# A change to a kernel

A Trainium2 kernel in raw Bass. Each change is traced through the code before it is run; then its result is given, and at the end why.

## The inputs

The reference program's inputs, by name, type and shape:

~~~text
x: float32 [2048, 128]
adj: float32 [2048, 2048]
L0_gnn_W_proj: float32 [128, 128]
L0_gnn_b_proj: float32 [128]
L0_gnn_W_gcn: float32 [128, 128]
L0_gnn_b_gcn: float32 [128]
L0_ffn_Wg: float32 [128, 8]
L0_ffn_bg: float32 [8]
L0_ffn_bias: float32 [8]
L0_ffn_W1: float32 [8, 128, 256]
L0_ffn_b1: float32 [8, 256]
L0_ffn_W2: float32 [8, 256, 128]
L0_ffn_b2: float32 [8, 128]
L1_gnn_w: float32 [128, 128]
L1_ffn_ln1_w: float32 [128]
L1_ffn_ln2_w: float32 [128]
L1_ffn_wq: float32 [128, 128]
L1_ffn_wk: float32 [64, 128]
L1_ffn_wv: float32 [64, 128]
L1_ffn_wo: float32 [128, 128]
L1_ffn_router_w: float32 [8, 128]
L1_ffn_w1: float32 [8, 341, 128]
L1_ffn_w2: float32 [8, 128, 341]
L1_ffn_w3: float32 [8, 341, 128]
~~~

## The kernel

This version passes the check below. Parts that the changes do not touch are left out, as marked.

~~~python
from contextlib import ExitStack
import concourse.bass as bass
from concourse import mybir
F32 = mybir.dt.float32
F16 = mybir.dt.float16
BF16 = mybir.dt.bfloat16
I32 = mybir.dt.int32
ALU = mybir.AluOpType
ACT = mybir.ActivationFunctionType
AX_X = mybir.AxisListType.X
P = 128
T = 2048
D = 128
NT = T // P
CW = 512
NC = T // CW
TPC = CW // P
# ... lines 18 to 25 left out
E1 = 8
H1 = 341
KS1 = [(0, 128), (128, 128), (256, 85)]
# ... lines 29 to 32 left out
SLOTS = (2 * T + E1 * (P - 1)) // P
IDS = ((0, FIRST), (FIRST, SLOTS))
OPEN_END = 2 * EARLY + E1
BLOCKS = E1 * NT
# ... lines 37 to 43 stand in the diff
SX = 32.0
SW = 256.0
SH = 8.0
SQ = 8.0
class Chain:
# ... lines 49 to 60 left out
    def turn_ends(self, per):
        assert self.here == per, (self.here, per)
# ... lines 63 to 66 left out
def program(nc, x_in, adj_t, adj_in, w_proj, b_proj, w_gcn, b_gcn, f0_wg, f0_bg, f0_bias, f0_w1, f0_b1,
            f0_w2, f0_b2, g1_w, ln1, ln2, wq, wk, wv, wo, w_router, f1_w1, f1_w2, f1_w3, cos_t, sin_t, out):
    with ExitStack() as ctx:
# ... lines 70 to 73 left out
        A = sb("A", [P, NT, T])
        x = sb("x", [P, NT, D])
        xn = sb("xn", [P, NT, D])
        G = sb("G", [P, NT, D])
# ... lines 78 to 87 left out
        wg16 = sb("wg16", [P, 2, 8], F16)
        gbias = sb("gbias", [P, 2, 8])
        b2_sb = sb("b2_sb", [8, D])
# ... lines 91 to 146 left out
        watt = R[:, o:o + 456].bitcast(F16).rearrange("p (s n) -> p s n", s=2)
        WQ, WQR, WK, WKR, WV, WR = 0, 128, 256, 320, 384, 448
        o += 456
        A16 = A[:, :, :].bitcast(F16)
        KQ = 3 * HD
        def slot(c, j, n=1):
            return A[:, j:j + n, CW * c:CW * c + CW]
        def half(c, j, k):
            return A16[:, j, 2 * CW * c + CW * k:2 * CW * c + CW * k + CW]
# ... lines 156 to 159 left out
        def values(t, kv):
            o = CW * (t // TPC) + NKV * HD * (t % TPC) + HD * kv
            return A[:, 3, o:o + HD]
        def q16(c, part):
            return half(c, 4, part)
        def k16(c, part):
            return half(c, 5, part)[0:NKV * HD]
        rope = slot(0, 6, 6)
        yT = A[:, 0, :].rearrange("p (c t) -> p c t", c=NC)
        o_sb = [A[:, 1, CW * c:CW * c + CW] for c in range(NC)]
        d_sb = [A[:, j, CW * c:CW * c + CW] for c, j in ((1, 14), (1, 15), (0, 14), (3, 15))]
        squares = A[:, 14, 0:CW].rearrange("p (t d) -> p t d", t=TPC)
        Pb = slot(3, 6, 8).rearrange("p (b h) t -> p b h t", b=2)
        THREE_FROM = 3 * TPC
        def probabilities(n, pair):
            b = n % 2 if n < THREE_FROM else n % 3
            if b == 2:
                return A[:, 4 + pair, 0:2 * CW].rearrange("p (h t) -> p h t", h=2)
# ... lines 178 to 182 left out
        pm = A[:, 15, o:o + NH * TPC * NC].rearrange("p (h q b) -> p h q b", h=NH, q=TPC)
        o += NH * TPC * NC
        m32 = A[:, 15, o:o + 16].rearrange("p (h q) -> p h q", h=NH)
        o = 4 * T + 848
        ident_b = R[:, o:o + 64].bitcast(BF16)
        ident_h = R[:, o + 64:o + 128].bitcast(F16)
        mask_ts = R[:, o + 128:o + 192].bitcast(BF16)
        mask_st = R[:, o + 192:o + 256].bitcast(BF16)
# ... lines 191 to 201 stand in the diff
        def row_of(which, t):
            return (second_rows if which else first_rows)[:, t, :]
        G_flat = G[:, :, :].rearrange("p t d -> p (t d)")
        HOMES = [(15, G_flat), (6, A[:, 4, T - 6 * RW:]), (4, A[:, 5, T - 4 * RW:]), (14, R[:, ROWS_AT:])]
        homes = [home[:, RW * n:RW * n + RW] for count, home in HOMES for n in range(count)]
        assert WSPLIT // 2 <= T - 6 * RW and len(homes) == SLOTS and ROWS_AT + HOMES[-1][0] * RW <= 4 * T
        XB = 6
        BATCHES = (1, 2, 3, 3, 4, 4, 1, 3, 4, 4, 4, 4, 2)
        ENDS = [sum(BATCHES[:b + 1]) for b in range(len(BATCHES))]
        assert ENDS[5] == FIRST and ENDS[-1] == SLOTS
        batch_of = [b for b, count in enumerate(BATCHES) for _ in range(count)]
        def slot_rows(n):
            return homes[n]
        def loaded_target(n):
            return slot_rows(n)[:, D + 1:D + 2].bitcast(I32)
        def loaded_targets(n, count):
            first = 0
            for size, home in HOMES:
                if first <= n < first + size:
                    assert n + count <= first + size
                    rows = home[:, RW * (n - first):RW * (n - first + count)].rearrange("p (s w) -> p s w", w=RW)
# ... lines 223 to 229 stand in the diff
        def slot_out(n):
            return A[:, n // 16, P * (n % 16):P * (n % 16) + P]
        def pair_rows(c):
            n = OPEN_END - NC - 1 + c
            assert SLOTS - WB <= n < OPEN_END
            return A[:, 6 + n % WB, 0:2 * CW]
        def free_cols(c, a, n):
            return A[:, 3, CW * c + CW // 2 + a:CW * c + CW // 2 + a + n]
# ... lines 238 to 245 left out
        many, pos_i = [v.bitcast(F16) for v in many], [v.bitcast(I32) for v in pos_i]
# ... lines 247 to 251 left out
        block_f, block_i = ids_of(table(0, 0, SLOTS)), ids_of(table(0, 40, SLOTS).bitcast(I32))
        o = 4 * T + 848 + 512
        lower_h, ones_h = R[:, o:o + 64].bitcast(F16), R[:, o + 64:o + 128].bitcast(F16)
        upto = R[:, o + 128:o + 192].rearrange("p (a b) -> p a b", b=E1)
        slot_no = R[0:1, o + 192:o + 192 + SLOTS]
        filled, touched = R[0:1, o + 256:o + 256 + EARLY], R[0:1, o + 272:o + 272 + NT]
        expert_no, region = R[:, o + 288:o + 296], R[:, o + 296:o + 304]
        scratch = A[0:1, 14, 2 * CW + H1 + 1:2 * CW + H1 + 1 + (SLOTS - FIRST) * 3 * E1]
        empty_rows = xn[:, :, :].rearrange("p t d -> p (t d)")[:, 0:EMPTY_ROWS * RW].rearrange("p (b w) -> p b w", w=RW)
        spare, target = R[:, o + 304:o + 304 + SLOTS].bitcast(I32), R[:, o + 344:o + 344 + SLOTS].bitcast(I32)
        assert o + 384 <= 5 * T
        xT16 = xT[:, :].bitcast(F16)
        xT16 = xT[:, :].bitcast(F16)
        lg1 = R[:, 2 * NT * RW:2 * NT * RW + 10 * NT * 8].rearrange("p (n t e) -> p n t e", n=10, e=8)
# ... lines 266 to 272 stand in the diff
        s_small = sem("small_loaded")
        s_A = [sem(f"adj_tile_{j}_loaded") for j in range(NT)]
        s_const = sem("constants_made")
# ... lines 276 to 369 left out
        s_x4 = sem("attention_added")
# ... lines 371 to 378 left out
        s_whi = sem("expert1_weights_high")
        s_wlo = sem("expert1_weights_low")
# ... lines 381 to 383 left out
        s_hh = sem("hidden1_ready")
        s_ghi = sem("hidden1_high")
        s_glo = sem("hidden1_low")
        s_y1 = sem("expert1_output")
# ... lines 388 to 391 left out
        s_yc = sem("slot_output_copied")
# ... lines 393 to 406 left out
        s_wst, s_pair = s_x[0:2], [None, *s_ld0, s_x[3], s_attw]
# ... lines 408 to 418 left out
        before = {(0, 0): [("w", 3)],
                  (0, 1): [("v", 2), ("qa", 2), ("qb", 2), ("qsum", 2)],
                  (0, 2): [("qlow", 2), ("ka", 2), ("kb", 2), ("ksum", 2)],
                  (0, 3): [("klow", 2)],
                  (1, 0): [("qa", 3), ("qb", 3), ("qsum", 3)],
                  (1, 1): [("qlow", 3), ("ka", 3), ("kb", 3), ("ksum", 3)],
# ... lines 425 to 445 left out
        for c in range(NC):
# ... lines 447 to 450 left out
            for turn, step in enumerate(own):
# ... lines 452 to 464 left out
        TILES = [slice(0, GTS[0]), slice(GTS[0], EARLY), slice(EARLY, NT)]
        DIRECT = (1, 1, 2)
        pool_steps = []
        for c in range(NC):
            mine = [n for n, step in enumerate(steps) if step[0] == c]
            pool_steps += mine[:-DIRECT[c]] if c < NC - 1 else []
        sum_no = {n: 2 * k for k, n in enumerate(pool_steps)}
# ... lines 472 to 480 left out
        X_BANK, GATE_BANK, UP_BANK, Y_BANK = 6, 0, 2, 4
        def x_bank(n):
# ... lines 483 to 492 stand in the diff
        STEPS_AT = {2 + n: ends for n, ends in enumerate(zip(STEP_BOUNDS, STEP_BOUNDS[1:]))}
        block = ctx.enter_context(nc.Block())
# ... lines 495 to 514 left out
        flat0 = lambda v, s: v[:, s].rearrange("p k d -> p (k d)")
# ... lines 516 to 521 left out
        def _(sp):
            for g in range(NC):
                w = slice(TPC * g, TPC * g + TPC)
# ... lines 525 to 536 left out
            for j in range(NT):
                sp.dma_start(A[:, j, :], adj_t[j]).then_inc(s_A[j], 16)
                for i in ROWS_BEHIND.get(j, ()):
                    load_rows(i)
            def load_expert0(s, e):
                sp.dma_start(st_w1[:, s, :], f0_w1[bass.ds(e, 1), :, :].rearrange("a p h -> (a p) h")).then_inc(s_ld0[s], 16)
                sp.dma_start(st_w2[:, s, :, :], f0_w2[bass.ds(e, 1), :, :, :].rearrange("a p k d -> (a p) k d")).then_inc(s_ld0[s], 16)
                sp.dma_start(st_b1[:, s, :], f0_b1[bass.ds(e, 1), :, :].rearrange("a p k -> (a p) k")).then_inc(s_ld0[s], 16)
            with many_entries(sp):
                sp.dma_start(a_row, adj_in[0]).then_inc(g_load, 16)
                with sp.Fori(1, NT) as i:
                    sp.wait_ge(g_sq, i)
                    sp.dma_start(a_row, adj_in[bass.ds(i, 1), :, :].rearrange("a p t -> (a p) t")).then_inc(g_load, 16)
# ... lines 550 to 573 left out
            def load_expert1(s, e):
                sp.dma_start(v13[:, s, 0, :], f1_w1[bass.ds(e, 1), :, :].rearrange("a p h -> (a p) h")).then_inc(s_ld1[s], 16)
                sp.dma_start(v13[:, s, 1, :], f1_w3[bass.ds(e, 1), :, :].rearrange("a p h -> (a p) h")).then_inc(s_ld1[s], 16)
                sp.dma_start(v2[:, s, 0:2, :], f1_w2[bass.ds(e, 1), 0:2 * P, :].rearrange("a (k p) d -> (a p) k d", p=P)
                             ).then_inc(s_ld1[s], 16)
                sp.dma_start(v2[0:KS1[2][1], s, 2, :], f1_w2[bass.ds(e, 1), 2 * P:H1, :].rearrange("a p d -> (a p) d")
                             ).then_inc(s_ld1[s], 16)
            def stack(c, of_queries):
# ... lines 582 to 584 left out
                for n, part in enumerate(order):
                    for j in range(pairs):
                        sp.dma_start(A16[HD * n:HD * n + HD, first + j, 2 * CW * c:2 * CW * c + 2 * CW],
                                     src(c, part)[2 * HD * j:2 * HD * (j + 1)]).then_inc(s_stack[c], 16)
            def stack_row_max(c):
                sp.wait_ge(s_negT, c + 1)
                for j in range(NH // 2):
                    row = A16[KQ:KQ + 1, j, 2 * CW * c:2 * CW * c + 2 * CW]
                    sp.dma_start(row, neg_rows[2 * TPC * j:2 * TPC * (j + 1), c, :]
                                 ).then_inc(s_nrow[j], 16)
            def store_split(e):
                sp.wait_ge(s_wlo, e + 1)
                sp.dma_start(w_split[e], split1[:, e % 2]).then_inc(s_wst[e % 2], 16)
                if e + 2 < E1:
                    load_expert1(e % 2, e + 2)
            for c in range(2):
                stack(c, True)
                stack(c, False)
            stack_row_max(0)
# ... lines 604 to 614 left out
            store_split(3)
            store_split(4)
            stack_row_max(2)
            stack_row_max(3)
            for e in (5, 6, 7):
                store_split(e)
            sp.dma_start(w_split[E1], split1[:, (E1 - 1) % 2]).then_inc(s_wst[(E1 - 1) % 2], 16)
            place = {}
            def read_blocks(b):
                g = 0 if ENDS[b] <= FIRST else 1
                o = ENDS[b] - BATCHES[b]
                i = o - IDS[g][0]
                if i == 0:
                    sp.wait_ge(s_route, BLOCKS_KNOWN[g])
                _, places = nc.values_load_multi_w_load_instructions(block_i[g][0:1, i:i + BATCHES[b]], (mybir.EngineType.SP,),
                                                                     min_val=0, max_val=BLOCKS, skip_runtime_bounds_check_because=CLAMPED)
                for n, v in zip(range(o, ENDS[b]), places):
                    place[n] = v
# ... lines 633 to 639 stand in the diff
                g = 0 if ENDS[b] <= FIRST else 1
                o = ENDS[b] - BATCHES[b]
                if b >= XB:
# ... lines 643 to 645 left out
                for n in range(o, ENDS[b]):
                    sp.dma_start(slot_rows(n), blocks_in[bass.ds(place[n], 1), :, :].rearrange("a p w -> (a p) w")
# ... lines 648 to 652 left out
            def load_pairs_of_tile(q):
                t = TPC * (NC - 1) + q
                sp.dma_start(pair_rows(NC - 1)[:, 2 * D * q:2 * D * q + 2 * D],
# ... lines 656 to 658 left out
            for s in range(2):
                sp.wait_ge(s_wst[s], AGAIN + 16 * (E1 // 2 + s))
# ... lines 661 to 675 left out
            for n in range(WB, FIRST):
# ... lines 677 to 686 left out
            for n in range(ENDS[-2], SLOTS):
# ... lines 688 to 691 left out
            sp.wait_ge(s_scat[1], 16 * (SLOTS - OPEN_END))
# ... lines 693 to 699 left out
        def _(pool):
# ... lines 701 to 730 left out
            def split_expert0(s, count, free):
# ... lines 732 to 739 left out
                pool.tensor_tensor(w1l[:, s], st_w1[:, s], w1h[:, s], ALU.subtract).then_inc(s_w1s, 1)
                chain(times(flat0(w2h, s), flat0(st_w2, s), 1))
                pool.tensor_tensor(w2l[:, s], st_w2[:, s], w2h[:, s], ALU.subtract).then_inc(s_w2, 1)
# ... lines 743 to 765 left out
            for g in range(NC):
                w = slice(TPC * g, TPC * g + TPC)
# ... lines 768 to 782 left out
            pool.iota(slot_no, pattern=[[1, SLOTS]], base=0, **whole)
            pool.iota(spare, pattern=[[P, SLOTS]], base=2 * T, channel_multiplier=1).then_inc(s_made, 1)
            def rows_root(g):
                w = slice(TPC * g, TPC * g + TPC)
# ... lines 787 to 792 left out
                last.then_inc(s_mc, 1)
                pool.wait_ge(s_mc, g + 2)
            def low_weights(e):
# ... lines 796 to 802 stand in the diff
                for pair in range(2):
                    last = pool.memset(head_sums(c, pair), 0.0)
# ... lines 805 to 815 left out
            def router_root(g):
                w = slice(TPC * g, TPC * g + TPC)
# ... lines 818 to 823 left out
            def residual(g):
                w = slice(TPC * g, TPC * g + TPC)
                flat = lambda v: v[:, w, :].rearrange("p a d -> p (a d)")
                pool.tensor_tensor(flat(x), flat(x), flat(xn), ALU.add).then_inc(s_x4, 1)
            for g in range(NC - 1):
                rows_root(g)
            chain(pool.tensor_scalar(factor[:, 3:4], cols[:, 3:4], SW, None, ALU.mult))
            pool.wait_ge(s_agg1, NC)
            pool.memset(v2[:, :, 2, :], 0.0).then_inc(s_made, 1)
            for n in pool_steps:
# ... lines 834 to 845 left out
                if (c, turn) == (1, 2):
                    pool.wait_ge(s_hn, NC)
                    pool.wait_ge(s_kr, NC)
                    for which, rows in enumerate((first_rows, second_rows)):
                        last = pool.iota(rows[:, :, D + 1].bitcast(I32), pattern=[[2 * P, NT]], base=which, channel_multiplier=2)
                    last.then_inc(s_made, 1)
            def scatter_rows(g, t, which):
                late = int(g == GROUPS - 1)
# ... lines 854 to 862 stand in the diff
                pool.indirect_dma_start(out=slots_out[:, :],
                                        out_offset=bass.IndirectOffsetOnAxis(ap=loaded_target(n) if n < FIRST else target[:, n:n + 1], axis=0),
                                        in_=slot_out(n), in_offset=None,
                                        bounds_check=2 * T + SLOTS * P - 1).then_inc(s_scat[g], 16)
# ... lines 867 to 884 left out
            for g in range(NC - 1):
                residual(g)
# ... lines 887 to 906 stand in the diff
            for dst, src in first:
                act.dma_start(dst, src).then_inc(s_first, 16)
# ... lines 909 to 914 left out
            def row_sums(i):
                act.wait_ge(s_row[row_buffer(i)], 16 * sum(row_buffer(k) == row_buffer(i) for k in range(i + 1)))
                act.activation(row_tile(i), row_tile(i), ACT.Copy, accum_out=sm[:, 11, i:i + 1]).then_inc(s_rs, 1)
# ... lines 918 to 932 left out
            with many_entries(act):
                with act.Fori(0, NT) as i:
                    act.wait_ge(g_sq, i + 1)
                    act.activation(f_row, f_row, ACT.Tanh).then_inc(g_tanh, 1)
                    for q in range(4):
                        act.wait_ge(g_tr, 4 * i + q + 1)
                        act.wait_ge(g_mm, 4 * i + q + 1)
                        act.activation(rT[:, q % 2, :], ps[:, 6 + q % 2, :], ACT.Copy).then_inc(g_cp, 1)
                act.wait_ge(g_mm, 4 * NT + 2)
                features(g_feat)
            def high_parts(n):
                g = n % NC
                act.wait_ge(s_tr, NC + n + 1)
                act.activation(xh[:, CW * g:CW * g + CW], ps[:, 2 + n % 2, :], ACT.Copy, scale=SX).then_inc(s_xhi, 1)
            act.sem_inc(s_relu, 4)
            def relu(i, gg, k):
# ... lines 949 to 952 left out
                act.activation(h32[:, u % 4, :], ps[:, H_BANKS[u % 4], :], ACT.Relu, bias=b1[:, s, k:k + 1],
                               scale=1.0 / (SX * SW))
                act.activation(hh_hi[:, gg % 4, k, :], ps[:, H_BANKS[u % 4], :], ACT.Relu, bias=b1s[:, s, k:k + 1],
                               scale=SH / (SX * SW)).then_inc(s_relu, 1)
            def bias2_copy(half):
                act.wait_ge(s_cT, half + 1)
                act.activation(combT[:, 2 * CW * half:2 * CW * half + 2 * CW], ps[0:8, 4:6, :], ACT.Copy).then_inc(s_cTc, 1)
# ... lines 960 to 963 left out
            act.activation(flat0(w2h, 0), flat0(st_w2, 0), ACT.Copy, scale=SW).then_inc(s_b1s, 1)
# ... lines 965 to 993 left out
            def aggregate_copy(c):
# ... lines 995 to 997 left out
                act.activation(hagg[:, c % 2, :], ps[:, c % 2, :], ACT.Copy).then_inc(s_hagg, 1)
# ... lines 999 to 1001 left out
            def high1(c):
                act.wait_ge(s_tr1, c + 1)
                act.activation(th[:, CW * c:CW * c + CW], ps[:, 3, :], ACT.Copy, scale=SX).then_inc(s_thi, 1)
            def high_queries(c):
                act.wait_ge(s_qr, c + 1)
                act.activation(q16(c, 0), rope[:, 2, :], ACT.Copy).then_inc(s_qhi, 1)
            def values_and_high_keys(c):
                act.wait_ge(s_vp, c + 1)
                act.activation(A[:, 3, CW * c:CW * c + TPC * NKV * HD], ps[:, 3, 0:TPC * NKV * HD],
                               ACT.Copy, scale=1.0 / (SX * SW)).then_inc(s_V, 1)
                high_keys(c)
            def high_keys(c):
                act.wait_ge(s_kr, c + 1)
                act.activation(k16(c, 0), rope[0:NKV * HD, 5, :], ACT.Copy).then_inc(s_khi, 1)
# ... lines 1016 to 1028 left out
            def high_of_rows(c):
                act.wait_ge(s_rm, unit_no[("tr", c)] + 1)
                act.activation(th[:, CW * c:CW * c + CW], ps[:, unit_bank[("tr", c)], :], ACT.Copy, scale=SX).then_inc(s_thi, 1)
            def router_rows(c, which):
# ... lines 1033 to 1035 left out
                for t in range(TPC * c, TPC * c + TPC):
                    last = act.activation(row_of(which, t)[:, 0:D], xn[:, t, :], ACT.Copy, scale=rd[:, t:t + 1])
                last.then_inc(s_fn2 if which else s_fn, 1)
            def row_squares():
                c = NC - 1
                act.wait_ge(s_rmf, unit_no[("out", c)] + 1)
                for q in range(TPC):
                    t = TPC * c + q
                    last = act.activation(squares[:, q, :], xn[:, t, :], ACT.Square, accum_out=sm[:, 9, t:t + 1])
# ... lines 1045 to 1048 left out
            def high_weights(e):
                act.wait_ge(s_ld1[e % 2], AGAIN + 64 * (e // 2 + 1))
                if e >= 2:
                    act.wait_ge(s_wst[e % 2], AGAIN + 16 * (e // 2))
                s = e % 2
# ... lines 1054 to 1060 stand in the diff
                    act.wait_ge(s_h3, n - 1)
                act.activation(x16[2 * (n % 2)], ps[:, x_bank(n), 0:P], ACT.Copy, scale=SX).then_inc(s_sxh, 1)
            for n, (c, j) in enumerate(steps):
                t0 = max(0, P * (j - TPC * c))
                for pair in range(2):
# ... lines 1066 to 1070 left out
                    act.activation(probabilities(n, pair)[:, :, t0:CW], ps[:, 2 * pair:2 * pair + 2, t0:CW], ACT.Exp,
                                   scale=1.0 / (SQ * SQ * float(HD) ** 0.5)).then_inc(s_p, 1)
                for what in units_at[(c, j)]:
                    if what[0] == "t":
                        act.wait_ge(s_rm, unit_no[what] + 1)
                        act.activation(th[:, CW * what[1]:CW * what[1] + CW], ps[:, unit_bank[what], :], ACT.Copy,
                                       scale=SX).then_inc(s_thi, 1)
# ... lines 1078 to 1092 left out
                if last_step(c, j):
                    act.wait_ge(s_den, min(c + 1, NC - 1))
                    act.wait_ge(s_pv, n + 1)
                    last = act.activation(d_sb[c], ps[:, 7, :], ACT.Copy)
                    if c < NC - 1:
                        last = act.activation(o_sb[c], ps[:, 6, :], ACT.Copy)
                    last.then_inc(s_od, 1)
            def silu(n):
                act.wait_ge(s_h1, n + 1)
                if n >= 2:
                    act.wait_ge(s_hh, n - 1)
                act.activation(silu_sb[n % 2], ps[:, GATE_BANK + n % 2, 0:3 * P], ACT.Silu, scale=1.0 / (SX * SW)).then_inc(s_silu, 1)
            def high_hidden(n):
# ... lines 1106 to 1112 stand in the diff
            row_squares()
            slot_high(0)
            for k in range(SLOTS):
                if k == 1:
                    high_of_rows(NC - 1)
                if k + 1 < SLOTS:
                    slot_high(k + 1)
                if k == 2:
# ... lines 1121 to 1127 stand in the diff
            for n in range(SLOTS - 4, SLOTS):
                copy_output(n)
            for c in range(NC - 1):
# ... lines 1131 to 1136 left out
        def _(pe):
            def transpose_rows(g, bank):
                for q in range(TPC):
                    last = pe.transpose(ps[:, bank, P * q:P * q + P], xn[:, TPC * g + q, :], ident[:, :])
# ... lines 1141 to 1361 left out
            def unit(what):
# ... lines 1363 to 1371 left out
                if what[0] == "max":
                    _, t, h, b = what
# ... lines 1374 to 1514 left out
            for n, step in enumerate(steps):
# ... lines 1516 to 1527 left out
                for part in order:
                    if part in among:
                        upto = min(len(todo), among[part] if ends else -(-len(todo) * among[part] // len(among)))
# ... lines 1531 to 1533 left out
                    if part == "values":
                        times_values(n)
                    elif part == "ones":
                        denominators(n)
                    elif part in range(NH) and n + 1 < len(steps):
                        scores(n + 1, part)
            def rows_there(b):
                return AGAIN + 16 * sum(BATCHES[b % XB:b + 1:XB])
            def slot_transpose(n):
# ... lines 1543 to 1548 left out
                    pe.wait_ge(s_sxl, n)
                pe.transpose(ps[:, x_bank(n), 0:P], slot_rows(n)[:, 0:D], ident[:, :]).then_inc(s_sT, 1)
            def hidden1(n):
# ... lines 1552 to 1557 stand in the diff
                    else:
                        pe.wait_ge(free, n - 1)
                    for k, (k0, r) in enumerate(KS1):
# ... lines 1561 to 1583 stand in the diff
            slot_transpose(0)
            for k in range(SLOTS + 3):
                if k + 1 < SLOTS:
                    slot_transpose(k + 1)
                if k < SLOTS:
# ... lines 1589 to 1598 left out
        def _(dve):
# ... lines 1600 to 1602 left out
            def statistics(g, src, rms=False):
# ... lines 1604 to 1609 left out
                w = slice(TPC * g, TPC * g + TPC)
# ... lines 1611 to 1613 left out
            def normalise(n, g, src, dst):
                dve.wait_ge(s_rstd, n)
                for t in range(TPC * g, TPC * g + TPC):
                    last = dve.tensor_scalar(dst[:, t, :], src[:, t, :], mv[:, t, 0:1], rstd[:, t:t + 1], ALU.subtract, ALU.mult)
# ... lines 1618 to 1621 left out
            for g in range(NC):
                normalise(g + 1, g, x, xn)
# ... lines 1624 to 1626 left out
            def square(j):
# ... lines 1628 to 1631 left out
                dve.scalar_tensor_tensor(out=fbuf[:, j % FB, :], in0=A[:, j, :], scalar=0.0, in1=A[:, j, :],
# ... lines 1633 to 1650 left out
            split(wg16[:, 0, :], wg16[:, 1, :], wg32[:, :], SW).then_inc(s_wg, 1)
# ... lines 1652 to 1691 left out
            def low_parts(n):
                g = n % NC
                dve.wait_ge(s_xhi, n + 1)
                dve.scalar_tensor_tensor(out=xl[:, CW * g:CW * g + CW], in0=ps[:, 2 + n % 2, :], scalar=SX,
                                         in1=xh[:, CW * g:CW * g + CW], op0=ALU.mult, op1=ALU.subtract).then_inc(s_xlo, 1)
            def low_weights(lo, src, hi):
                dve.scalar_tensor_tensor(out=lo, in0=src, scalar=SW, in1=hi, op0=ALU.mult, op1=ALU.subtract).then_inc(s_w00, 1)
# ... lines 1699 to 1725 left out
            def low(i, gg):
                for k in range(K0):
# ... lines 1728 to 1730 left out
                    dve.scalar_tensor_tensor(out=hh_lo[:, gg % 4, k, :], in0=h32[:, u % 4, :], scalar=SH,
                                             in1=hh_hi[:, gg % 4, k, :], op0=ALU.mult, op1=ALU.subtract).then_inc(s_hlo, 1)
# ... lines 1733 to 1755 left out
            def turn(i, first, last):
                for gg in range(2 * NC):
# ... lines 1758 to 1761 left out
                    if first and gg == 1:
                        pick(chain, dve, 1, lg[:, 5], lg)
                        dve.tensor_tensor(sm[:, 2], sm[:, 1], sm[:, 0], ALU.subtract).then_inc(s_diff, 1)
# ... lines 1765 to 1846 left out
            def low1(c):
                dve.wait_ge(s_thi, c + 1)
                dve.scalar_tensor_tensor(out=tl[:, CW * c:CW * c + CW], in0=ps[:, 3, :], scalar=SX,
                                         in1=th[:, CW * c:CW * c + CW], op0=ALU.mult, op1=ALU.subtract).then_inc(s_tlo, 1)
# ... lines 1851 to 1861 left out
            def low_of_rotated(c, parts, b0, ready, done, high_done, low_done, dst):
                dve.wait_ge(high_done, c + 1)
                dve.tensor_tensor(dst(c, 1), rope[0:parts, b0 + 2, :], dst(c, 0), ALU.subtract).then_inc(low_done, 1)
# ... lines 1865 to 2013 left out
            def unit(what):
# ... lines 2015 to 2017 left out
                if what[0] == "max":
                    _, t, h, b = what
# ... lines 2020 to 2031 left out
                elif what[0] == "out":
                    c = what[1]
                    dve.tensor_tensor(rows(xn, c), ps[:, bank, :], rows(xn, c), ALU.add).then_inc(s_rmf, 1)
# ... lines 2035 to 2047 left out
                elif what[0] == "tr":
# ... lines 2049 to 2053 left out
                    dve.scalar_tensor_tensor(out=tl[:, CW * c:CW * c + CW], in0=ps[:, bank, :], scalar=SX,
                                             in1=th[:, CW * c:CW * c + CW], op0=ALU.mult, op1=ALU.subtract).then_inc(s_rmf, 1)
# ... lines 2056 to 2065 left out
                elif what[0] == "t":
                    c = what[1]
                    dve.wait_ge(s_thi, c + 1)
                    dve.scalar_tensor_tensor(out=tl[:, CW * c:CW * c + CW], in0=ps[:, bank, :], scalar=SX,
                                             in1=th[:, CW * c:CW * c + CW], op0=ALU.mult, op1=ALU.subtract).then_inc(s_rmf, 1)
# ... lines 2071 to 2083 left out
                elif what[0] in ("qlow", "klow"):
# ... lines 2085 to 2088 left out
                    dve.tensor_tensor(dst(c, 1), rope[0:parts, b0 + 2, :], dst(c, 0), ALU.subtract).then_inc(low_done, 1)
                    dve.wait_ge(low_done, c + 1)
                elif what[0] == "v":
                    c = what[1]
                    dve.tensor_scalar(A[:, 3, CW * c:CW * c + TPC * NKV * HD], ps[:, bank, 0:TPC * NKV * HD],
                                      1.0 / (SX * SW), None, ALU.mult).then_inc(s_rmf, 1)
                elif what[0] == "logit":
                    c = what[1]
                    dve.tensor_scalar(lg1[:, 0, TPC * c:TPC * c + TPC], ps[:, bank, 0:8 * TPC].rearrange("p (t e) -> p t e", e=8),
                                      1.0 / (SX * SW), None, ALU.mult).then_inc(s_rmf, 1)
# ... lines 2099 to 2107 left out
            def router_rows(c):
                dve.wait_ge(s_r2, c + 1)
                for t in range(TPC * c, TPC * c + TPC):
                    last = dve.tensor_scalar(first_rows[:, t, 0:D], xn[:, t, :], rd[:, t:t + 1], None, ALU.mult)
                last.then_inc(s_fn, 1)
            def row_statistics(c):
                for t in range(TPC * c, TPC * c + TPC):
                    last = dve.bn_stats(bst[:, t, :], xn[:, t, :])
# ... lines 2116 to 2119 left out
            def mean_square(g):
                w = slice(TPC * g, TPC * g + TPC)
                dve.wait_ge(s_squares, SQUARES + 1)
                dve.tensor_scalar(ve[:, w], sm[:, 9, w], 1.0 / D, EPS_RMS, ALU.mult, ALU.add).then_inc(s_ms, 1)
# ... lines 2124 to 2149 left out
            for step in steps:
                for what in units_at[step]:
                    unit(what)
# ... lines 2153 to 2168 stand in the diff
                if n >= FIRST and n == ENDS[batch_of[n]] - count:
                    dve.tensor_tensor(target[:, n:n + count], loaded_targets(n, count), spare[:, n:n + count], ALU.min)
                dve.scalar_tensor_tensor(out=x16[2 * (n % 2) + 1], in0=ps[:, x_bank(n), 0:P], scalar=SX, in1=x16[2 * (n % 2)],
                                         op0=ALU.mult, op1=ALU.subtract).then_inc(s_sxl, 1)
            def add_pairs(c):
                dve.wait_ge(s_pairs[c], pairs_base[c] + 16)
                dve.wait_ge(s_x4, c + 1)
# ... lines 2176 to 2185 left out
            router_rows(NC - 1)
            for k in range(SLOTS):
                if k >= 1:
# ... lines 2189 to 2195 stand in the diff
                if k == 2:
                    unit(("logit", NC - 1))
                if k in STEPS_AT:
                    for step in range(*STEPS_AT[k]):
# ... lines 2200 to 2205 stand in the diff
                y = pair_rows(NC - 1)[:, 2 * D * q:2 * D * q + 2 * D]
                mine = x[:, TPC * (NC - 1) + q, :]
                chain(dve.tensor_tensor(mine, y[:, 0:D], mine, ALU.add))
# ... lines 2209 to 2215 stand in the diff
          "f0_w2", "f0_b2", "g1_w", "ln1", "ln2", "wq", "wk", "wv", "wo", "w_router", "f1_w1", "f1_w2", "f1_w3",
          "cos_t", "sin_t"]
def lay_out(a):
# ... lines 2219 to 2224 left out
    pairs = lambda v: v.reshape(-1, 2, HD, D).transpose(0, 2, 1, 3).reshape(-1, D).T
    d = {
# ... lines 2227 to 2230 left out
        "f0_w2": a["L0_ffn_W2"].reshape(E0, K0, P, D).transpose(0, 2, 1, 3), "f0_b2": a["L0_ffn_b2"],
# ... lines 2232 to 2238 left out
def kernel(**inputs):
# ... lines 2240 to 2244 left out
    args = [nc.dram_tensor(f"in_{n}", arrays[n].shape, mybir.dt.from_np(arrays[n].dtype), kind="ExternalInput").ap()
            for n in _NAMES]
    args.append(nc.dram_tensor("out", (P, NT, D), F32, kind="ExternalOutput").ap())
    program(nc, *args)
    r = run_bass_kernel_spmd(nc, [{f"in_{n}": arrays[n] for n in _NAMES}], core_ids=[0])
    return np.ascontiguousarray(r.results[0]["out"].transpose(1, 0, 2).reshape(T, D))
~~~

## The check

Each version is built for the chip and then run in the instruction-level simulator with its race detector on. The run must end, and the outputs must be finite and agree with the reference within bounds. A version can fail by a data race, a semaphore race, a deadlock, NaN or inf, wrong values, a read of memory that it has not written, or a refusal by the build. The simulator fills memory that was never written with NaN and refuses most reads of bytes that still belong to an earlier tile.

## Change 1, to the kernel above

~~~diff
--- before.py
+++ after.py
@@ -37,7 +37,10 @@
 EMPTY_ROWS = 8
 RW = D + 2
 W13 = 4 * H1
-WSPLIT = W13 + 2 * 3 * D
+W2F = 3 * D
+WSPLIT = W13 + 2 * W2F
+WHOLE = WSPLIT + 2 * W2F
+IN_FP32 = 10
 NH = 4
 NKV = 2
 HD = 32
@@ -191,11 +194,18 @@
         neg_rows = R[0:NH * TPC, o + 256:o + 256 + 64 * NC].bitcast(F16).rearrange("p (c t) -> p c t", c=NC)
         v13 = A[:, 6:8, CW:CW + 2 * H1].rearrange("p s (m h) -> p s m h", m=2)
         v2 = A[:, 8:10, CW:CW + 3 * D].rearrange("p s (k d) -> p s k d", k=3)
-        split1 = A16[:, 12:14, 0:WSPLIT]
+        split1 = A16[:, 12:14, 0:WHOLE]
+        scaled_second = A[:, 12:14, WSPLIT // 2:WHOLE // 2]
         WB, EARLY_WB = 12, 8
-        w1s = [A16[:, j, 0:WSPLIT] for j in (*range(6, 14), 15, 14, 4, 5)]
-        first_part = lambda part: slice(2 * H1 * part, 2 * H1 * part + 2 * H1)
-        second_part = lambda part: slice(W13 + 3 * D * part, W13 + 3 * D * part + 3 * D)
+        w1s_rows = (*range(6, 14), 15, 14, 4, 5)
+        w1s = [A16[:, j, 0:WSPLIT] for j in w1s_rows]
+        second_part = lambda part: slice(W2F * part, W2F * part + W2F)
+        first_part = lambda part: slice(2 * W2F + 2 * H1 * part, 2 * W2F + 2 * H1 * part + 2 * H1)
+        def slot_parts(n):
+            j = w1s_rows[n % WB]
+            if n < IN_FP32:
+                return A16[:, j, 0:W13], A[:, j, W13 // 2:W13 // 2 + W2F]
+            return A16[:, j, 2 * W2F:WSPLIT], A16[:, j, 0:2 * W2F]
         first_rows = R[:, 0:NT * RW].rearrange("p (t w) -> p t w", w=RW)
         second_rows = R[:, NT * RW:2 * NT * RW].rearrange("p (t w) -> p t w", w=RW)
         ROWS_AT = 2 * NT * RW + 10 * NT * 8
@@ -223,7 +233,11 @@
                     return rows[:, :, D + 1].bitcast(I32)
                 first += size
         silu_sb = [A[:, 6 + n, 3 * CW:3 * CW + 3 * P] for n in range(2)]
+        first_g32 = [A[:, j, 3 * CW:3 * CW + 3 * P] for j in (10, 11, 9, 12)]
         g32 = [A[:, 8 + n, 3 * CW:3 * CW + 3 * P] for n in range(2)]
+        assert IN_FP32 % 4 == 2
+        def hidden_of(n):
+            return first_g32[n % 4] if n < IN_FP32 else g32[n % 2]
         g16 = [A16[:, 10 + n // 2, 6 * CW + CW * (n % 2):6 * CW + CW * (n % 2) + 3 * P] for n in range(6)]
         g16 += [A16[:, 13, 7 * CW:7 * CW + 3 * P], g_last[:, :]]
         x16 = [A16[:, 13, 6 * CW + P * n:6 * CW + P * n + P] for n in range(4)]
@@ -266,7 +280,7 @@
         th, tl = xT16[:, 0:T], xT16[:, T:2 * T]
         slots_in = nc.dram_tensor("slots_in", ((BLOCKS + 1) * P, RW), F32, kind="Internal").ap()
         slots_out = nc.dram_tensor("slots_out", (2 * T + SLOTS * P, D), F32, kind="Internal").ap()
-        w_split = nc.dram_tensor("w_split", (E1 + 1, P, WSPLIT), F16, kind="Internal").ap()
+        w_split = nc.dram_tensor("w_split", (E1 + 1, P, WHOLE), F16, kind="Internal").ap()
         ps = ctx.enter_context(nc.psum_tensor("ps", [P, 8, CW], F32))
         s_x = [sem(f"x_chunk{g}_loaded") for g in range(NC)]
         s_first = sem("first_operands_loaded")
@@ -483,10 +497,7 @@
             return Y_BANK + 1 - n if n < 2 else X_BANK
         inverse_rows = A[:, 14, 0:CW]
         PREPARE_AT = {(0, 1): 0, (0, 2): 1, (0, 3): 2, (1, 2): 3, (1, 5): 4, (2, 4): 5, (2, 8): 6, (3, 4): 7}
-        OUT_FIRST = 0
         ON_SCALAR = 2
-        LOW_ON_POOL = 3
-        LOW_IN_FRONT = 3
         PACE = 2 * (len(steps) - len([c for c, _ in steps if c == NC - 1]) + 11)
         LOW_AT = {(0, 1): 0, (0, 2): 1, (1, 0): 2, (1, 2): 3, (1, 5): 4}
         STEP_BOUNDS = (0, CHOSEN, WEIGHED, 33, 38, ROUTE_STEPS[2])
@@ -633,7 +644,8 @@
             def load_weights(n):
                 if n >= WB:
                     sp.wait_ge(s_y1, n - WB + 1)
-                sp.dma_start(w1s[n % WB], w_split[bass.ds(place[n] // NT, 1), :, :].rearrange("a p w -> (a p) w")
+                o = 2 * W2F if n < IN_FP32 else 0
+                sp.dma_start(w1s[n % WB], w_split[bass.ds(place[n] // NT, 1), :, o:o + WSPLIT].rearrange("a p w -> (a p) w")
                              ).then_inc(s_w1l[n % WB], 16)
             blocks_in = slots_in.rearrange("(b p) w -> b p w", p=P)
             def load_slot_rows(b):
@@ -796,7 +808,7 @@
                 pool.wait_ge(s_whi, e + 1)
                 s = e % 2
                 pool.tensor_tensor(split1[:, s, first_part(1)], flat0(v13, s), split1[:, s, first_part(0)], ALU.subtract)
-                pool.tensor_tensor(split1[:, s, second_part(1)], flat0(v2, s), split1[:, s, second_part(0)], ALU.subtract).then_inc(s_wlo, 1)
+                pool.tensor_tensor(split1[:, s, second_part(1)], scaled_second[:, s], split1[:, s, second_part(0)], ALU.subtract).then_inc(s_wlo, 1)
             def clear_sums(c):
                 if c:
                     pool.wait_ge(s_od, c)
@@ -854,9 +866,6 @@
                 pool.indirect_dma_start(out=slots_in[:, :],
                                         out_offset=bass.IndirectOffsetOnAxis(ap=pos_i[g][:, GTS[g] * which + t:GTS[g] * which + t + 1], axis=0),
                                         in_=row_of(which, TILES[g].start + t), in_offset=None, bounds_check=BLOCKS * P - 1).then_inc(s_in[late], 16)
-            def low_hidden(n):
-                pool.wait_ge(s_ghi, n + 1)
-                pool.tensor_tensor(g16[2 * (n % 4) + 1], g32[n % 2], g16[2 * (n % 4)], ALU.subtract).then_inc(s_glo, 1)
             def scatter_output(n):
                 g = 0 if n < OPEN_END else 1
                 pool.wait_ge(s_yc, n + 1)
@@ -887,20 +896,11 @@
             router_root(NC - 1)
             pool.wait_ge(s_fn, NC)
             chain(pool.tensor_copy(second_rows[:, TILES[2], 0:D], first_rows[:, TILES[2], 0:D]))
-            for n in range(LOW_IN_FRONT):
-                low_hidden(n)
-                if n == 1:
-                    residual(NC - 1)
-                if n >= LOW_IN_FRONT - OUT_FIRST:
-                    scatter_output(n - LOW_IN_FRONT + OUT_FIRST)
             pool.wait_ge(s_route, ROUTE_BASE[2] + POSITIONED)
             for t in range(GTS[2]):
                 for which in range(2):
                     scatter_rows(2, t, which)
-            for n in range(OUT_FIRST, SLOTS):
-                pace = LOW_ON_POOL - 1 + 2 * (n - OUT_FIRST) // 3
-                if pace > n:
-                    pool.wait_ge(s_yc, pace)
+            for n in range(SLOTS):
                 scatter_output(n)
         @block.scalar
         def _(act):
@@ -1054,7 +1054,7 @@
                 act.activation(split1[:, s, first_part(0)], flat0(v13, s), ACT.Copy, scale=factor[:, 3:4])
                 act.activation(split1[:, s, second_part(0)], flat0(v2, s), ACT.Copy, scale=SW)
                 act.activation(flat0(v13, s), flat0(v13, s), ACT.Copy, scale=factor[:, 3:4])
-                act.activation(flat0(v2, s), flat0(v2, s), ACT.Copy, scale=SW).then_inc(s_whi, 1)
+                act.activation(scaled_second[:, s], flat0(v2, s), ACT.Copy, scale=SW).then_inc(s_whi, 1)
             def slot_high(n):
                 act.wait_ge(s_sT, n + 1)
                 if n >= 2:
@@ -1106,7 +1106,7 @@
                 act.wait_ge(s_hh, n + 1)
                 if n >= 4:
                     act.wait_ge(s_y1, n - 3)
-                act.activation(g16[2 * (n % 4)], g32[n % 2], ACT.Copy).then_inc(s_ghi, 1)
+                act.activation(g16[2 * (n % 4)], hidden_of(n), ACT.Copy).then_inc(s_ghi, 1)
             def copy_output(n):
                 act.wait_ge(s_y1, n + 1)
                 act.activation(slot_out(n), ps[:, Y_BANK + n % 2, 0:P], ACT.Copy, scale=slot_rows(n)[:, D:D + 1]).then_inc(s_yc, 1)
@@ -1121,7 +1121,7 @@
                     router_exp(2, TILES[2])
                 if k >= 4:
                     copy_output(k - 4)
-                if k >= 1:
+                if k - 1 >= IN_FP32:
                     high_hidden(k - 1)
                 silu(k)
             high_hidden(SLOTS - 1)
@@ -1552,6 +1552,7 @@
                 pe.wait_ge(s_w1l[n % WB], weights_base[n % WB] + 16 * (n // WB + 1))
                 pe.wait_ge(s_sxl, n + 1)
                 hi, lo = x16[2 * (n % 2)], x16[2 * (n % 2) + 1]
+                first_weights, _ = slot_parts(n)
                 for m, (bank, free, ready) in enumerate(((GATE_BANK, s_silu, s_h1), (UP_BANK, s_hh, s_h3))):
                     if n < 2:
                         pe.wait_ge(s_p, 2 * len(steps))
@@ -1561,23 +1562,32 @@
                         for i, (part, a) in enumerate(((0, hi), (0, lo), (1, hi))):
                             w = r if m else P
                             o = H1 * m + k0
-                            last = pe.matmul(ps[0:w, bank + n % 2, P * k:P * k + P], w1s[n % WB][:, 2 * H1 * part + o:2 * H1 * part + o + w], a,
+                            last = pe.matmul(ps[0:w, bank + n % 2, P * k:P * k + P], first_weights[:, 2 * H1 * part + o:2 * H1 * part + o + w], a,
                                              start=i == 0, stop=i == 2, skip_group_check=True)
                     last.then_inc(ready, 1)
             def output1(n):
-                pe.wait_ge(s_glo, n + 1)
+                if n < IN_FP32:
+                    pe.wait_ge(s_hh, n + 1)
+                else:
+                    pe.wait_ge(s_glo, n + 1 - IN_FP32)
                 if n < 2:
                     pe.wait_ge(s_rmf, last_of_steps)
                 else:
                     pe.wait_ge(s_yc, n - 1)
-                hi, lo = g16[2 * (n % 4)], g16[2 * (n % 4) + 1]
-                i = 0
-                for k, (_, r) in enumerate(KS1):
-                    for a, part in ((hi, 0), (hi, 1), (lo, 0)):
-                        o = W13 + 3 * D * part + D * k
-                        last = pe.matmul(ps[:, Y_BANK + n % 2, 0:P], a[0:r, P * k:P * k + P],
-                                         w1s[n % WB][0:r, o:o + D], start=i == 0, stop=i == 8)
-                        i += 1
+                _, second_weights = slot_parts(n)
+                y = ps[:, Y_BANK + n % 2, 0:P]
+                if n < IN_FP32:
+                    for k, (_, r) in enumerate(KS1):
+                        last = pe.matmul(y, hidden_of(n)[0:r, P * k:P * k + P], second_weights[0:r, D * k:D * k + D],
+                                         start=k == 0, stop=k == 2)
+                else:
+                    hi, lo = g16[2 * (n % 4)], g16[2 * (n % 4) + 1]
+                    i = 0
+                    for k, (_, r) in enumerate(KS1):
+                        for a, part in ((hi, 0), (hi, 1), (lo, 0)):
+                            o = W2F * part + D * k
+                            last = pe.matmul(y, a[0:r, P * k:P * k + P], second_weights[0:r, o:o + D], start=i == 0, stop=i == 8)
+                            i += 1
                 last.then_inc(s_y1, 1)
             for what in ("dt", "db", "out"):
                 unit((what, NC - 1))
@@ -2153,16 +2163,20 @@
             def hidden(n):
                 dve.wait_ge(s_silu, n + 1)
                 dve.wait_ge(s_h3, n + 1)
-                if n >= 2:
-                    dve.wait_ge(s_ghi, n - 1)
-                    dve.wait_ge(s_glo, n - 1)
-                dve.scalar_tensor_tensor(out=g32[n % 2], in0=ps[:, UP_BANK + n % 2, 0:3 * P], scalar=SH / (SX * SW),
+                i = n - IN_FP32
+                if i < 0:
+                    if n >= 4:
+                        dve.wait_ge(s_y1, n - 3)
+                elif i < 2:
+                    dve.wait_ge(s_y1, IN_FP32 - 3)
+                else:
+                    dve.wait_ge(s_ghi, i - 1)
+                    dve.wait_ge(s_glo, i - 1)
+                dve.scalar_tensor_tensor(out=hidden_of(n), in0=ps[:, UP_BANK + n % 2, 0:3 * P], scalar=SH / (SX * SW),
                                          in1=silu_sb[n % 2], op0=ALU.mult, op1=ALU.mult).then_inc(s_hh, 1)
             def low_hidden(n):
-                dve.wait_ge(s_ghi, n + 1)
-                if n == LOW_ON_POOL:
-                    dve.wait_ge(s_glo, LOW_ON_POOL)
-                dve.tensor_tensor(g16[2 * (n % 4) + 1], g32[n % 2], g16[2 * (n % 4)], ALU.subtract).then_inc(s_glo, 1)
+                dve.wait_ge(s_ghi, n + 1 - IN_FP32)
+                dve.tensor_tensor(g16[2 * (n % 4) + 1], hidden_of(n), g16[2 * (n % 4)], ALU.subtract).then_inc(s_glo, 1)
             def slot_low(n):
                 dve.wait_ge(s_sxh, n + 1)
                 count = BATCHES[batch_of[n]]
@@ -2189,7 +2203,7 @@
                     hidden(k - 1)
                 if k + 1 < SLOTS:
                     slot_low(k + 1)
-                if k - 1 >= LOW_ON_POOL:
+                if k - 1 >= IN_FP32:
                     low_hidden(k - 1)
                 if k == 1:
                     unit(("tr", NC - 1))
@@ -2200,6 +2214,8 @@
                         route(step, TILES[2], 2)
             hidden(SLOTS - 1)
             low_hidden(SLOTS - 1)
+            last_rows = slice(TPC * (NC - 1), NT)
+            chain(dve.tensor_tensor(x[:, last_rows, :], x[:, last_rows, :], xn[:, last_rows, :], ALU.add))
             def add_pairs_of_tile(q):
                 before = (16 * 3 * (E0 // 2), 16 * 3 * (E0 // 2), AGAIN, AGAIN + 16 * (2 * 2 + 5))[q]
                 dve.wait_ge(s_pair[1 + q], before + 16)
@@ -2209,7 +2225,6 @@
                 dve.tensor_tensor(mine, y[:, D:2 * D], mine, ALU.add).then_inc(s_fin, 1)
             for c in range(NC - 1):
                 add_pairs(c)
-            dve.wait_ge(s_x4, NC)
             for q in range(TPC):
                 add_pairs_of_tile(q)
 _NAMES = ["x_in", "adj_t", "adj_in", "w_proj", "b_proj", "w_gcn", "b_gcn", "f0_wg", "f0_bg", "f0_bias", "f0_w1", "f0_b1",
~~~

### Trace

1. Hunks in order.
- Constants: `W2F`=384, `WSPLIT`=1364+768=2132, `WHOLE`=2900, `IN_FP32`=10.
- Views: `split1` widens to 2900 f16 and `scaled_second` is new on rows 12 and 13. `second_part` and `first_part` swap places, and `slot_parts` is new.
- `first_g32` (rows 10, 11, 9, 12) and `hidden_of` are new.
- `w_split` widens in DRAM, and three pacing names go.
- SP: `load_weights` gains offset `o`.
- Pool: `low_weights` subtracts from `scaled_second`. `low_hidden`, `residual(NC - 1)` and the pace waits go.
- Scalar: the scaled copy goes to `scaled_second`, and `high_hidden` runs only for n>=10.
- PE: `hidden1` and `output1` use `slot_parts`, with an fp32 branch.
- Vector: `hidden` and `low_hidden` get new waits, and the last residual moves here.

2. Layout in `w_split`, in f16 elements: second high is 0:384, second low is 384:768. First parts are 768:1450 and 1450:2132. The fp32 second part is 2132:2900, because `A[:, 12:14, WSPLIT // 2:WHOLE // 2]` is fp32 columns 1066:1450. For n=0, `o`=768 and the load takes 768:2900, which is 2132 wide and fits `w1s`. In the slot the first parts sit at 0:1364 and the fp32 weights at 1364:2132, which is fp32 682:1066. `slot_parts` returns `A16[:, j, 0:W13]` and `A[:, j, 682:1066]`, so these match. For n=10, `o`=0 puts second parts at 0:768 and first parts at 768:2132, matching the other return. All offsets are even, so the fp32 view is 4-byte aligned.

3. Do the wider `split1` rows hit something? Columns now end at 1450 on rows 12 and 13. `Pb` starts at 1536, `rope` covers rows 6 to 11, `v13` and `v2` cover rows 6 to 9, and `x16` and `g16` start at f16 3072 (fp32 1536). No printed view of rows 12 and 13 meets 1066:1450. Some views in lines 91 to 146 and 238 to 251 are left out and are not guessed at.

4. Split sequence, e=0. Scalar writes the high parts, scales `v13` in place, then writes `scaled_second` and increments `s_whi` on that last activation. Pool waits `s_whi`>=1, subtracts, and increments `s_wlo`. SP waits `s_wlo`>=1 before the store and the load of expert 2 into `v13` and `v2`. Scalar is the last reader of `v2` and finished before `s_whi`. For e=2, `act.wait_ge(s_wst[e % 2], AGAIN + 16 * (e // 2))` covers the store of the whole `split1` row, and the new fp32 part lies inside that row. Partitions 85 to 127 of chunk 2 come from the pool memset of `v2`, so nothing stored there is unwritten.

5. Slots 6 and 7 are loaded into rows 12 and 13. The printed `sp.wait_ge(s_wst[s], AGAIN + 16 * (E1 // 2 + s))` waits for 4 and 5 stores, which is all of them including row `E1`. Reuse at n=12 waits `s_y1`>=1, so `output1(0)` has finished with its weights.

6. `hidden(0)` writes row 10, columns 1536:1920, an old `Pb` buffer. It waits `s_h3`>=1. `hidden1(0)` waits all `s_p`, and it follows the P·V matmuls on PE; matmuls start and complete in program order, as the Trainium skill's TensorE page states. So the exponentials and their PE readers are finished. Rows 11, 9 and 12 follow from n=1, 2, 3 the same way.

7. Reuse of `first_g32`: `hidden(4)` waits `s_y1`>=1, which is `output1(0)`; `hidden(9)` waits `s_y1`>=6, which is `output1(5)` on row 11. Each count names exactly the reader of that buffer.

8. The changeover. `g16[4]` and `g16[5]` of n=10 lie on row 12 and overlap the fp32 buffer of n=7, whose reader is finished only at `s_y1`>=8. `high_hidden(10)` waits only `s_y1`>=7. Is that a race? At k=11 Scalar runs `copy_output(k - 4)`, i.e. `copy_output(7)`, with `act.wait_ge(s_y1, n + 1)` = 8, before `high_hidden(10)`. The write is therefore behind that wait, and `low_hidden(10)` on Vector follows through `s_ghi`>=1.
- n=11 uses row 13 and `g_last`, with no overlap. Its `g32[1]` on row 9 overlaps n=6, and `hidden(11)` waits `s_y1`>=7, exactly enough.
- n=12 takes row 10 (n=8) behind `copy_output(9)`, `s_y1`>=10. n=13 takes row 11 (n=9) behind `copy_output(10)`.

9. Counts at the tail. `s_ghi` and `s_glo` now count from n=10. `hidden(12)` waits both >=1, the readers of `g32[0]` at n=10. `output1(10)` waits `s_glo`>=1. With `SLOTS`=5112//128=39, `output1(38)` waits 29, and `low_hidden` runs for n=10 to 38, which is 29 increments. A single engine now increments `s_glo`, where Pool and Vector shared it before.

10. `output1(n)` for n<10: `hidden_of(n)[0:r, ...]` and `second_weights[0:r, ...]` are both fp32, K is 128, 128, 85, and the output is 128 columns in bank 4 or 5. `start=k == 0` clears and the rest add. Scales are `SH` on the hidden side and `SW` on the weights, as in the f16 branch, so `copy_output` needs no change. It waits `s_hh`>=n+1, which `hidden(n)` raises; Y reuse stays behind `s_yc`>=n-1.

11. Deadlock? `hidden(9)` at Vector k=10 needs `output1(5)`. That needs `s_hh`>=6 and `s_yc`>=4, i.e. `copy_output(3)` at Scalar k=7, all earlier work. The PE line that issues `output1` is left out; the 3 extra trips suggest n=k-3, giving PE k=8. `hidden1(8)` there needs `slot_low(8)` at Vector k=7 and `hidden(6)` for the bank, both earlier. No cycle is found.

12. Pool removals. The waits lost are `s_ghi`, the pace on `s_yc`, and whatever order the residual gave. Each `scatter_output(n)` retains `pool.wait_ge(s_yc, n + 1)`. `slot_out(n)` has its own place for each n. `target` is ordered through `slot_low`, `s_sxl`, PE, `s_y1` and `s_yc`. `scatter_rows(2, ...)` waits on the route as before, and routing does not wait on a scatter in the printed lines.

13. The moved residual adds `xn` tiles 12 to 15 into `x` on Vector. Vector itself wrote that `xn` in `unit("out")`, and its later wait on `s_squares` in `mean_square` covers the write, since `row_squares` on Scalar first waits for that `s_rmf`; `empty_rows` covers only 1040 columns, tiles 0 to 8. `chain(...)` orders it before `add_pairs_of_tile`. `add_pairs` needs `s_x4` up to 3, which `residual(0..2)` supplies, and the wait for `NC` is removed. Later order to the output goes through `s_fin`.

14. Could the fp32 bits carried as f16 read as NaN? Load and store are plain same-dtype copies, so bits are kept, and PE reads them only as fp32. The Trainium skill does not say how a checker views such a copy.

15. Weighing: the riskiest new access is the write of `g16[4]` on row 12 over the n=7 fp32 buffer, closed by `copy_output(7)` standing in front of `high_hidden(10)`. What remains is an unprinted view at rows 12 and 13, columns 1066:1450, and finiteness checks on the f16-typed copy. The forecast is a pass.

Verdict before the run: it passes the check (chance of passing: 82 in 100).

### Result

The version produced NaN or inf.

~~~text
NonfiniteError: A has 1362 nan elements, 0.36691810344827586%
~~~

## Trying a fix

The message counts 1362 NaN elements in a view of `A`. 1362 divided by 0.0036691810 is 371200, which is 128 × 2900, exactly one `split1[:, s]` of width `WHOLE` in f16, the source of the stores to `w_split`. Change 1 put fp32 values in its last 768 elements. The low half of an fp32 word is arbitrary mantissa bits, so about one in 32 reads as an f16 NaN. Without the zeros on partitions 85 to 127 of chunk 2, 43648 words remain, which predicts 1364. Step 14 raised the doubt but left it open. The copies need a dtype in which both kinds of content are finite. An fp32 view does this: a pair of finite f16 values never fills the fp32 exponent with ones. Both stores and `load_weights` carry the slip.

~~~diff
--- before.py
+++ after.py
@@ -197,4 +197,5 @@
         split1 = A16[:, 12:14, 0:WHOLE]
         scaled_second = A[:, 12:14, WSPLIT // 2:WHOLE // 2]
+        split1_words = A[:, 12:14, 0:WHOLE // 2]
         WB, EARLY_WB = 12, 8
         w1s_rows = (*range(6, 14), 15, 14, 4, 5)
@@ -281,5 +282,5 @@
         slots_in = nc.dram_tensor("slots_in", ((BLOCKS + 1) * P, RW), F32, kind="Internal").ap()
         slots_out = nc.dram_tensor("slots_out", (2 * T + SLOTS * P, D), F32, kind="Internal").ap()
-        w_split = nc.dram_tensor("w_split", (E1 + 1, P, WHOLE), F16, kind="Internal").ap()
+        w_split = nc.dram_tensor("w_split", (E1 + 1, P, WHOLE // 2), F32, kind="Internal").ap()
         ps = ctx.enter_context(nc.psum_tensor("ps", [P, 8, CW], F32))
         s_x = [sem(f"x_chunk{g}_loaded") for g in range(NC)]
@@ -606,5 +607,5 @@
             def store_split(e):
                 sp.wait_ge(s_wlo, e + 1)
-                sp.dma_start(w_split[e], split1[:, e % 2]).then_inc(s_wst[e % 2], 16)
+                sp.dma_start(w_split[e], split1_words[:, e % 2]).then_inc(s_wst[e % 2], 16)
                 if e + 2 < E1:
                     load_expert1(e % 2, e + 2)
@@ -630,5 +631,5 @@
             for e in (5, 6, 7):
                 store_split(e)
-            sp.dma_start(w_split[E1], split1[:, (E1 - 1) % 2]).then_inc(s_wst[(E1 - 1) % 2], 16)
+            sp.dma_start(w_split[E1], split1_words[:, (E1 - 1) % 2]).then_inc(s_wst[(E1 - 1) % 2], 16)
             place = {}
             def read_blocks(b):
@@ -645,6 +646,7 @@
                 if n >= WB:
                     sp.wait_ge(s_y1, n - WB + 1)
-                o = 2 * W2F if n < IN_FP32 else 0
-                sp.dma_start(w1s[n % WB], w_split[bass.ds(place[n] // NT, 1), :, o:o + WSPLIT].rearrange("a p w -> (a p) w")
+                o = W2F if n < IN_FP32 else 0
+                sp.dma_start(A[:, w1s_rows[n % WB], 0:WSPLIT // 2],
+                             w_split[bass.ds(place[n] // NT, 1), :, o:o + WSPLIT // 2].rearrange("a p w -> (a p) w")
                              ).then_inc(s_w1l[n % WB], 16)
             blocks_in = slots_in.rearrange("(b p) w -> b p w", p=P)
~~~

Store and load now move the same bytes as 1450 and 1066 fp32 words. The offset is 384 words, the former 768 f16 elements, so `slot_parts` finds its data unchanged. Finite f16 pairs and fp32 weights both read as finite. Semaphore counts and space stay as they were. The risks are a left-out use of `w_split` that expects f16, and an ordering fault that the early stop hid; the trace's accounting of the changeover makes that less likely. Chance of passing: 84 in 100.

The patched version passed the check.

The run confirms that storing and loading the same bytes as fp32 words gets past the NaN report, and the whole version passes; it was not run on a chip. The patch only quiets the check: `w_split` receives the same bytes at the same places, with the same waits. It gives up no part of the change. `w1s` is left without a printed reader; whether a left-out line still reads it cannot be seen. No run tested the store hunks and the load hunk apart.

## Why change 1 failed

The message names only `A` and a count of NaN elements; the rule is inferred from that count, which fits the source of the store, and from the passing patch: the elements that a DMA moves are judged for finiteness in the dtype of the view through which it reads them. Before the change, `split1` and `w_split` carried only finite f16 values, so the f16 view was true to the contents. On a chip, the Trainium skill's DMA page calls the default operation a memcpy and has a cast where dtypes differ, which they do not in this f16 copy, so the old copy should be harmless (not run).

The trace in hindsight. Step 14 reached the place and left it open. It asked "Could the fp32 bits carried as f16 read as NaN?" and answered "bits are kept, and PE reads them only as fp32". That answers what the chip computes. It did not work out what the half-words read as if finiteness is judged on the elements a DMA moves in the dtype of the view through which it reads them.

The printed code allowed the test: `scaled_second` is a view of fp32 `A`, `split1` is a view of `A16`, and `w_split` was declared `F16`. For weights that fill the fp32 mantissa, a NaN pattern among so many lower halves was practically certain. The stated check lists "NaN or inf" as a failure of its own, beside the demand that the outputs be finite. Step 15 listed the copy as a remaining doubt, yet forecast a pass, and that forecast was wrong.

The recounted numbers hold in step 2 (the offsets), steps 7 and 8 (the buffer reuse) and step 9 (the 29 increments). Step 3 is false where it says that no printed view of rows 12 and 13 meets 1066:1450: `sp.dma_start(A[:, j, :], adj_t[j])` fills both whole rows. It did not cause this failure, and the patched version keeps the same columns.

To carry over. When a change packs data of one dtype into a buffer that a DMA moves under another float dtype, as fp32 under an f16 view here, ask what each element reads as in the dtype of the view through which the DMA reads it, because this simulator judges a DMA's elements by it. For finite f16 pairs, carrying the block as fp32 avoids the false NaN.
